# A change to a kernel

A Trainium2 kernel in raw Bass. Each change is traced through the code before it is run; then its result is given, and at the end why.

## The inputs

From the reference program:

~~~python
kernel_name = 'mk_adj_preln_d2_adj_r2_d3e357'
~~~

The reference program's inputs, by name, type and shape:

~~~text
x: float32 [128, 64, 256]
adj: int32 [128, 64, 64]
L0_gnn_attn_w: float32 [3, 512]
L0_gnn_attn_b: float32 [3]
L0_gnn_W1: float32 [3, 256, 1024]
L0_gnn_b1: float32 [3, 1024]
L0_gnn_W2: float32 [3, 1024, 256]
L0_gnn_b2: float32 [3, 256]
L0_gnn_g1: float32 [3, 256]
L0_gnn_beta1: float32 [3, 256]
L0_gnn_g2: float32 [3, 256]
L0_gnn_beta2: float32 [3, 256]
L1_gnn_weights: float32 [2, 256, 256]
L1_gnn_bias: float32 [16, 256]
~~~

## The kernel

This version passes the check below. Parts that the changes do not touch are left out, as marked.

~~~python
from contextlib import ExitStack
import concourse.bass as bass
from concourse import mybir
F32 = mybir.dt.float32
F16 = mybir.dt.float16
I32 = mybir.dt.int32
ALU = mybir.AluOpType
ACT = mybir.ActivationFunctionType
AX_X = mybir.AxisListType.X
P = 128
N = 64
D = 256
K = D // P
F = 4 * D
C = F // P
L = 3
LABELS = 16
R = 4
# ... lines 19 to 21 left out
RING = 4
# ... lines 23 to 25 left out
SA = 16.0
SP = 256.0
SW = 64.0
SL = 16.0
FFN_LAG = 3
class Unit:
    def __init__(self, B, j, units):
        self.B, self.j, self.units = B, j, units
        self.fixed = isinstance(B, int)
        self.p = j // TEAM % L
    def there(self):
        return not self.fixed or 0 <= self.B * TURN + self.j < self.units
    def group(self):
        return self.B * TEAM + (self.j // TURN * TEAM + self.j % TEAM)
    def turns_of_two(self):
        return self.B * (TEAM // 2) + ((self.j // TURN * TEAM + self.j % TEAM) // 2 + 1)
    def ends(self):
        return self.p == L - 1 and self.there()
    def starts(self):
        return self.p == 0 and self.there()
    def done(self, each, n=0):
        if not self.fixed:
            return self.B * (TURN * each) + (self.j * each + n)
        k = self.B * TURN + self.j
        return min(max(k, 0), self.units) * each + (n if self.there() else 0)
def gnn_block(nc, x, adj, adjt_g, attn_w, attn_b, w1, b1, w2, b2, g1, g1_row, beta1, beta1_row, g2, beta2, wl, lab, out):
# ... lines 52 to 56 left out
    with ctx:
        def sb(name, shape, dt=F32):
            return ctx.enter_context(nc.sbuf_tensor(name, shape, dt))
        def psum(name, shape, dt=F32):
            return ctx.enter_context(nc.psum_tensor(name, shape, dt))
        def sem(name):
            return ctx.enter_context(nc.semaphore(name))
        w1_hi = sb("w1_hi", [P, L, K, F], F16)
        w1_lo = sb("w1_lo", [P, L, K, F], F16)
        w2_hi = sb("w2_hi", [P, L, C, D], F16)
        w2_lo = sb("w2_lo", [P, L, C, D], F16)
        wl_hi = sb("wl_hi", [P, K, D], F16)
# ... lines 69 to 75 stand in the diff
        c1_r = sb("c1_r", [P, L, D])
        b2_r = sb("b2_r", [P, L, D])
        g2_r = sb("g2_r", [P, L, D])
        beta2_r = sb("beta2_r", [P, L, D])
        attn_r = sb("attn_r", [P, L, 2, D])
        attn_b_r = sb("attn_b_r", [P, L])
        g1_c = sb("g1_c", [P, L, K])
        g1_s = sb("g1_s", [P, L, K])
        beta1_c = sb("beta1_c", [P, L, K])
        b1_c = sb("b1_c", [P, L, C])
        b1_f = sb("b1_f", [P, L, C])
        ident = sb("ident", [P, P], F16)
        blocks = sb("blocks", [P, P])
        delta = sb("delta", [P, N])
        wl_eye = sb("wl_eye", [P, K, D])
        labels = sb("labels", [P, LABELS // 2])
# ... lines 92 to 98 stand in the diff
        off = [sb(f"off{i}", [P, R, N]) for i in range(TEAM)]
        xs = [sb(f"xs{i}", [P, R, D]) for i in range(3)]
        x_hi = sb("x_hi", [P, R, D], F16)
# ... lines 102 to 104 left out
        diag = sb("diag", [P, R, N])
        score = sb("score", [P, R, N])
        leaky = sb("leaky", [P, R, N])
        row_max = sb("row_max", [P, R])
        shifted = sb("shifted", [P, R, N])
        expd = sb("expd", [P, R, N])
        row_sum = sb("row_sum", [P, R])
        row_sum_s = sb("row_sum_s", [P, R])
        inv_sum = sb("inv_sum", [P, 2, R])
        p_hi = sb("p_hi", [P, R, P], F16)
        p_lo = sb("p_lo", [P, R, P], F16)
# ... lines 116 to 126 left out
        xn = y
# ... lines 128 to 133 left out
        shift = sb("shift", [P, 4, R])
        x2 = [sb(f"x2_{i}", [P, R, D]) for i in range(2)]
        r_hi = sb("r_hi", [P, R, D], F16)
# ... lines 137 to 155 stand in the diff
        adj_loaded = sem("adj_loaded")
        x_again_loaded = sem("x_again_loaded")
        adjt_loaded = sem("adjt_loaded")
        stored = sem("stored")
        masks = sem("masks")
        halves_set = sem("halves_set")
        c1_ready = sem("c1_ready")
        rows_scaled = sem("rows_scaled")
        g1s_ready = sem("g1s_ready")
        w1_hi_ready = sem("w1_hi_ready")
        w1_lo_ready = sem("w1_lo_ready")
        w2_hi_ready = sem("w2_hi_ready")
        w2_lo_ready = sem("w2_lo_ready")
        b1_summed = sem("b1_summed")
        b1_ready = sem("b1_ready")
# ... lines 171 to 178 left out
        in_ready = sem("in_ready")
# ... lines 180 to 188 left out
        exp_ready = sem("exp_ready")
        sum_ready = sem("sum_ready")
        sum_scaled = sem("sum_scaled")
        inv_ready = sem("inv_ready")
        p_hi_ready = sem("p_hi_ready")
        p_lo_ready = sem("p_lo_ready")
        p_turned = sem("p_turned")
# ... lines 196 to 221 left out
        xn_ready = sem("xn_ready")
        xg_ready = sem("xg_ready")
        x_ready = sem("x_ready")
        x_again_ready = sem("x_again_ready")
# ... lines 226 to 229 left out
        last_norm = sem("last_norm")
        r_hi_ready = sem("r_hi_ready")
        r_lo_ready = sem("r_lo_ready")
        r_turned = sem("r_turned")
        rt_ready = sem("rt_ready")
        adjt_h_ready = sem("adjt_h_ready")
        onehot_ready = sem("onehot_ready")
        counted = sem("counted")
        counts_ready = sem("counts_ready")
# ... lines 239 to 248 stand in the diff
            with eng.Fori(1, G // TEAM - 1) as B:
                for j in range(TURN):
                    body(B, j)
# ... lines 252 to 255 left out
        block = ctx.enter_context(nc.Block())
        def wait(eng, semaphore, value):
            if not isinstance(value, int) or value > 0:
# ... lines 259 to 275 stand in the diff
                sp.wait_ge(w2_lo_ready, L)
                sp.dma_start(stage2[:, 0:2 * K, :], wl).then_inc(stage2_in, 16)
                sp.dma_start(lab_f[:, :], lab).then_inc(lab_in, 16)
            def body(B, j):
                coming, e, v, a3 = (Unit(B, j + i, U) for i in (4, 3, -1, -3))
                if j == -BEFORE:
                    sp.dma_start(x_in[e.j % 2][:, :, :], x_g[0]).then_inc(x_loaded[e.j % 2], 16)
                if coming.starts():
                    n = coming.group()
                    wait(sp, in_ready, (n - 1) * R)
                    sp.dma_start(x_in[coming.j % 2][:, :, :], x_g[n]).then_inc(x_loaded[coming.j % 2], 16)
                if e.starts():
# ... lines 288 to 302 stand in the diff
                        sp.dma_start(adjt_in[s * N:(s + 1) * N, :], adjt_g[n]).then_inc(adjt_loaded, 16)
                if a3.ends():
                    g = a3.group()
                    sp.wait_ge(result_ready, g * 2 + 2)
                    sp.dma_start(out_g[g], result[:, :, :]).then_inc(stored, 16)
            program(sp, body)
            sp.wait_ge(stored, 16 * G)
        @block.gpsimd
        def _(pool):
# ... lines 312 to 320 left out
            nc.gpsimd.memset(p_hi[:, :, :], 0.0)
            nc.gpsimd.memset(p_lo[:, :, :], 0.0).then_inc(masks, 1)
            pool.wait_ge(masks, 1)
            mark(delta[:, :], [[-1, N]], 0).then_inc(masks, 1)
            pool.wait_ge(masks, 2)
            mark(delta[:, :], [[-1, N]], -N).then_inc(masks, 1)
# ... lines 327 to 339 stand in the diff
                nc.gpsimd.tensor_tensor(shift[:, ln, :], neg_mean[:, ln, :], rstd[:, ln, :], ALU.mult).then_inc(done, 1)
            def body(B, j):
                a2, v, now, w, e = (Unit(B, j + i, U) for i in (-2, -1, 0, 1, 3))
                if e.starts():
                    n = e.group()
                    pool.wait_ge(in_var, n * 2 + 2)
                    wait(pool, in_ready, n * R)
                    scale_and_shift(LN_IN, in_rstd, n * 2 + 1)
                if w.there():
# ... lines 349 to 354 stand in the diff
                    nc.gpsimd.tensor_tensor(x_again[:, :, :], x_again[:, :, :], rows_of(beta2_r, L - 1), ALU.add).then_inc(x_again_ready, 1)
                if w.there():
                    pool.wait_ge(u_var, w.done(2, 2))
# ... lines 358 to 360 left out
                    nc.gpsimd.tensor_tensor(hb[w.j % 2][:, :, :], h[:, :, :], rows_of(g1_r, w.p), ALU.mult).then_inc(hg_ready, 1)
                if v.there():
                    pool.wait_ge(y_var, v.done(2, 2))
                    scale_and_shift(LN_Y, y_rstd, v.done(2, 1))
                if w.there():
                    pool.wait_ge(hg_ready, w.done(1, 1))
                    nc.gpsimd.tensor_tensor(hb[w.j % 2][:, :, :], hb[w.j % 2][:, :, :], rows_of(c1_r, w.p), ALU.add).then_inc(hb_ready, 1)
                if a2.ends():
                    g = a2.group()
# ... lines 370 to 396 stand in the diff
                act.wait_ge(wl_steps, 2)
                nc.scalar.activation(wl_hi[:, :, :], wl_eye[:, :, :], ACT.Copy, scale=SL).then_inc(wl_hi_ready, 1)
                act.wait_ge(lab_in, 16)
# ... lines 400 to 409 stand in the diff
                            act.wait_ge(b1_ready, now.p + 1)
                        act.wait_ge(hidden, now.done(C, c + 1))
                        wait(act, act_lo_ready, now.done(C, c + 1 - RING))
                        nc.scalar.activation(act32[:, c % RING, :], ps_h[c % 2][:, :], ACT.Gelu, bias=b1_f[:, now.p, c:c + 1],
                                             scale=1.0 / (SA * SW)).then_inc(act_ready, 1)
                        act.wait_ge(act_ready, now.done(C, c + 1))
                        wait(act, second, now.done(2 * C, 2 * (c + 1 - RING)))
                        nc.scalar.activation(act_hi[:, c % RING, :], act32[:, c % RING, :], ACT.Copy, scale=SA).then_inc(act_hi_ready, 1)
                    if c == 0 and a3.ends():
                        g = a3.group()
                        act.wait_ge(counted, g + 1)
                        nc.scalar.activation(counts[:, :], ps_counts, ACT.Copy, scale=SL).then_inc(counts_ready, 1)
                    if c == 0 and w.there():
                        act.wait_ge(p_turned, w.done(1, 1))
                        wait(act, mixed, w.done(2))
                        nc.scalar.activation(pt[:, :, :, :].rearrange("p s r i -> p (s r i)"), ps_t[:, :],
                                             ACT.Copy).then_inc(pt_ready, 1)
                    if c == 1 and a3.ends():
                        g = a3.group()
                        act.wait_ge(r_turned, g * 2 + 1)
                        nc.scalar.activation(rt[:, 0, :, :], ps_s[:, :, :], ACT.Copy).then_inc(rt_ready, 1)
# ... lines 431 to 441 stand in the diff
                        act.wait_ge(u_rstd, w.done(2, 2))
                        for r in range(R):
                            nc.scalar.activation(h[:, r, :], u[:, r, :], ACT.Identity, bias=shift[:, LN_U, r:r + 1],
                                                 scale=rstd[:, LN_U, r:r + 1]).then_inc(h_ready, 1)
                    if c == 4 and s.there():
                        act.wait_ge(shift_ready, s.done(1, 1))
                        wait(act, p_lo_ready, s.done(2))
                        nc.scalar.activation(expd[:, :, :], shifted[:, :, :], ACT.Exp).then_inc(exp_ready, 1)
                    if c == 5 and v.there():
# ... lines 451 to 460 left out
                    if c in (1, 2) and e.starts():
                        n = e.group()
                        act.wait_ge(in_rstd, n * 2 + 2)
                        wait(act, u_ready, upto(now, R))
                        for r in HALVES[c - 1]:
                            nc.scalar.activation(xs[j % 3][:, r, :], x_in[e.j % 2][:, r, :], ACT.Relu, bias=shift[:, LN_IN, r:r + 1],
                                                 scale=rstd[:, LN_IN, r:r + 1]).then_inc(in_ready, 1)
                    if c == 7 and a2.ends():
                        g = a2.group()
                        act.wait_ge(last_rstd, g * 2 + 2)
                        wait(act, r_lo_ready, g)
# ... lines 472 to 477 stand in the diff
            dve.wait_ge(masks, 1)
            for s in range(2):
                rows = slice(s * N, (s + 1) * N)
                nc.vector.memset(blocks[rows, rows], 1.0)
                for l in range(LABELS // 2):
                    label = l + s * (LABELS // 2)
# ... lines 484 to 499 stand in the diff
                for s in range(2):
                    wait(dve, wl_steps, s)
                    nc.vector.tensor_tensor(wl_eye[:, :, :], wl_eye[:, :, :], both[:, :, s, :], ALU.add).then_inc(wl_steps, 1)
                dve.wait_ge(wl_hi_ready, 2)
                nc.vector.scalar_tensor_tensor(out=wl_lo[:, :, :], in0=wl_eye[:, :, :], scalar=SL, in1=wl_hi[:, :, :],
                                               op0=ALU.mult, op1=ALU.subtract).then_inc(wl_ready, 1)
                nc.vector.scalar_tensor_tensor(out=lab_lo[:, :], in0=lab_f[:, :], scalar=SL, in1=lab_hi[:, :],
                                               op0=ALU.mult, op1=ALU.subtract).then_inc(wl_ready, 1)
# ... lines 508 to 510 left out
            def aggregate(ln, mv_done, mv_value, var_done, eps=EPS, scale=1.0):
                for r in range(R):
                    nc.vector.bn_aggr(mv[:, ln, r, :], stats[:, ln, r, :]).then_inc(mv_done, 1)
                dve.wait_ge(mv_done, mv_value)
                nc.vector.tensor_scalar(var[:, ln, :], mv[:, ln, :, 1], eps, scale, ALU.add, ALU.mult).then_inc(var_done, 1)
# ... lines 516 to 539 stand in the diff
                                nc.vector.tensor_tensor_reduce(dots_junk[:, i, :], xs[s.j % 3][:, r, :], attn_r[:, s.p, i, :], 1.0 / SA,
                                                               attn_b_r[:, s.p:s.p + 1] if i == 0 else 0.0, ALU.mult, ALU.add,
                                                               s_ij[:, s.j % 2, i, r:r + 1]).then_inc(dots_ready, 1)
                    if c == 1 and s.there():
                        dve.wait_ge(dots_ready, s.done(2 * R, 2 * R))
# ... lines 545 to 557 stand in the diff
                        dve.wait_ge(inv_ready, w.done(1, 1))
                        for r in range(R):
                            if r % 2 == 0:
                                dve.wait_ge(mixed, w.done(2, r // 2 + 1))
                            nc.vector.scalar_tensor_tensor(out=u[:, r, :], in0=ps_a[r // 2][:, r % 2, :],
                                                           scalar=inv_sum[:, w.j % 2, r:r + 1], in1=xs[w.j % 3][:, r, :],
                                                           op0=ALU.mult, op1=ALU.add).then_inc(u_ready, 1)
                        dve.wait_ge(u_ready, w.done(R, R))
                        statistics(LN_U, u, u_stats)
# ... lines 567 to 573 stand in the diff
                                                           in1=hb[v.j % 2][:, 2 * i:2 * i + 2, :], op0=ALU.mult,
                                                           op1=ALU.add).then_inc(y_ready, 1)
                    if c == 3 and s.there():
                        dve.wait_ge(spread, s.done(1, 1))
                        dve.wait_ge(off_ready, s.group() + 1)
                        for r in range(R):
                            nc.vector.scalar_tensor_tensor(out=score[:, r, :], in0=ps_s32[:, r * N:(r + 1) * N],
                                                           scalar=s_ij[:, s.j % 2, 0, r:r + 1], in1=off[s.j % TEAM][:, r, :],
                                                           op0=ALU.add, op1=ALU.add).then_inc(scored, 1)
# ... lines 583 to 593 left out
                    if c == 4 and w.there():
                        dve.wait_ge(h_ready, w.done(R, R))
                        wait(dve, h_turned, w.done(2))
                        nc.vector.tensor_scalar(h_hi[:, :, :], h[:, :, :], SA, None, ALU.mult).then_inc(h_hi_ready, 1)
                        dve.wait_ge(h_hi_ready, w.done(1, 1))
                        nc.vector.scalar_tensor_tensor(out=h_lo[:, :, :], in0=h[:, :, :], scalar=SA, in1=h_hi[:, :, :],
                                                       op0=ALU.mult, op1=ALU.subtract).then_inc(h_lo_ready, 1)
                    if c == 5 and e.starts():
                        n = e.group()
                        dve.wait_ge(adj_loaded, n * 16 + 16)
                        nc.vector.tensor_tensor(adj_f[:, :, :], adj_in[:, :, :], delta[:, :].unsqueeze(1).to_broadcast([P, R, N]),
                                                ALU.add).then_inc(adj_f_ready, 1)
                        dve.wait_ge(adj_f_ready, n + 1)
# ... lines 607 to 613 stand in the diff
                        wait(dve, stored, g * 16)
                        i = c - 5
                        dve.wait_ge(mapped, g * 2 + i + 1)
# ... lines 617 to 649 stand in the diff
                        n = coming.group()
                        dve.wait_ge(x_loaded[coming.j % 2], coming.turns_of_two() * 16)
                        wait(dve, in_rstd, n * 2)
# ... lines 653 to 657 left out
                    if last_step:
                        dve.wait_ge(last_stats, a2.group() * R + R)
                    if entry_step:
                        dve.wait_ge(in_stats, coming.group() * R + R)
                    of, chunk = (v, C - 1) if c == 0 else (now, c - 1)
                    if of.there():
                        dve.wait_ge(act_hi_ready, of.done(C, chunk + 1))
                        nc.vector.scalar_tensor_tensor(out=act_lo[:, chunk % RING, :], in0=act32[:, chunk % RING, :], scalar=SA,
                                                       in1=act_hi[:, chunk % RING, :], op0=ALU.mult,
                                                       op1=ALU.subtract).then_inc(act_lo_ready, 1)
                    if tail_step:
                        aggregate(LN_Y, y_mv, v.done(R, R), y_var)
                    if mix_step:
                        aggregate(LN_U, u_mv, w.done(R, R), u_var, eps=EPS * SA ** 2)
                    if last_step:
# ... lines 673 to 688 stand in the diff
                for k in range(K):
                    for n, (a, b) in enumerate(((w1_hi, 0), (w1_hi, 1), (w1_lo, 0))):
                        mm = nc.tensor.matmul(ps_h[c % 2][:, :], a[:, v.p, k, c * P:(c + 1) * P], ht[v.j % 2][:, b, k, :],
                                              start=(k == 0 and n == 0), stop=(k == K - 1 and n == 2))
                mm.then_inc(hidden, 1)
            def second_product(v, c):
                pe.wait_ge(act_lo_ready, v.done(C, c + 1))
                for r in range(R):
                    if c == 0 and r % 2 == 0:
                        wait(pe, y_ready, v.done(2, r // 2 - 1))
                    for n, (a, b) in enumerate(((act_hi, w2_hi), (act_hi, w2_lo), (act_lo, w2_hi))):
                        mm = nc.tensor.matmul(ps_f[r // 2][:, r % 2, :], a[:, c % RING, r * P:(r + 1) * P], b[:, v.p, c, :],
                                              start=(c == 0 and r % 2 == 0 and n == 0), stop=(c == C - 1 and n == 2),
                                              skip_group_check=True)
                    if r % 2:
                        mm.then_inc(second, 1)
            def turn(to_hi, hi, to_lo, lo, done):
                for to, of in ((to_hi, hi), (to_lo, lo)):
                    for r in range(R):
                        for k in range(K):
                            mm = nc.tensor.transpose(to[:, k, r * P:(r + 1) * P], of[:, r, k * P:(k + 1) * P], ident[:, :])
                    mm.then_inc(done, 1)
            ps_t_k = ps_t[:, :].rearrange("p (k r) -> p k r", k=K)
            pe.wait_ge(masks, MASK_STEPS)
# ... lines 713 to 727 stand in the diff
                    if c == 0 and w.there():
                        pe.wait_ge(p_lo_ready, w.done(2, 2))
                        wait(pe, ht_ready, upto(now, 2))
                        for i, of in enumerate((p_hi, p_lo)):
                            for r in range(R):
                                mm = nc.tensor.transpose(ps_t[:, (i * R + r) * P:(i * R + r + 1) * P], of[:, r, :], ident[:, :])
                        mm.then_inc(p_turned, 1)
                    if c == 1 and a3.ends():
                        g = a3.group()
                        pe.wait_ge(r_lo_ready, g + 1)
                        wait(pe, ht_ready, upto(now, 2))
                        wait(pe, pt_ready, upto(w, 1))
                        turn(ps_s, r_hi, ps_t_k, r_lo, r_turned)
                    if c == 1 and w.there():
# ... lines 742 to 749 left out
                        for r in range(R):
                            for n, (a, b) in enumerate(((0, x_hi), (0, x_lo), (1, x_hi))):
                                mm = nc.tensor.matmul(ps_a[r // 2][:, r % 2, :], pt[:, a, r, :], b[:, r, :],
# ... lines 753 to 762 left out
                    if c in (3, 4) and a3.ends():
# ... lines 764 to 768 left out
                        for r in HALVES[c - 3]:
                            tile = slice(r * P, (r + 1) * P)
                            for n, (a, b) in enumerate(((0, wl_hi), (0, wl_lo), (1, wl_hi))):
                                for k in range(K):
# ... lines 773 to 775 left out
                            mm = nc.tensor.matmul(ps_a[r // 2][:, r % 2, :], counts[:, tile], lab_lo[:, :], start=False, stop=True)
                            if r % 2:
                                mm.then_inc(mapped, 1)
                    if c == 6 and w.there():
                        pe.wait_ge(h_lo_ready, w.done(1, 1))
                        wait(pe, scored, upto(s, R))
                        wait(pe, pt_ready, upto(w, 1))
# ... lines 783 to 788 stand in the diff
                            pe.wait_ge(result_ready, g * 2 - 1)
                        pe.wait_ge(onehot_ready, g * 2 + 2)
                        wait(pe, u_ready, upto(w, R))
                        for l in range(LABELS // 2):
                            mm = nc.tensor.matmul(ps_counts, pick[:, l, :], onehot[:, l, :],
                                                  start=(l == 0), stop=(l == LABELS // 2 - 1))
                        mm.then_inc(counted, 1)
                    if c < FFN_LAG and v.there():
                        second_product(v, c + C - FFN_LAG)
                    if c >= FFN_LAG and now.there():
                        second_product(now, c - FFN_LAG)
            program(pe, body)
def kernel(x, adj, L0_gnn_attn_w, L0_gnn_attn_b, L0_gnn_W1, L0_gnn_b1, L0_gnn_W2, L0_gnn_b2, L0_gnn_g1, L0_gnn_beta1,
# ... lines 802 to 810 left out
    def row(a):
# ... lines 812 to 838 left out
~~~

## The check

Each version is built for the chip and then run in the instruction-level simulator with its race detector on. The run must end, and the outputs must be finite and agree with the reference within bounds. A version can fail by a data race, a semaphore race, a deadlock, NaN or inf, wrong values, a read of memory that it has not written, or a refusal by the build. The simulator fills memory that was never written with NaN and refuses most reads of bytes that still belong to an earlier tile. The race detector takes semaphore waits and drains, with what follows from them, as order. Queue order serves between TensorE's matmuls and transposes, except in the row-tile case below; on another engine it does not order a compute instruction's write after an earlier compute instruction's read, whatever the distance. It also counts as data races, when nothing orders them, two engines on one PSUM bank and 32-partition quadrant, reads included; two matmuls from different row tiles of one tiling mode into one bank and quadrant; and two Pool instructions in which different Q7 cores both read or both write the same 16 partitions, the cores being counted from each operand's start partition. A wait on an engine's compute instruction covers its earlier compute instructions. Most reads of SBUF or PSUM bytes last written under another tensor's name are refused, padding included.

## Change 1, to the kernel above

~~~diff
--- before.py
+++ after.py
@@ -69,7 +69,7 @@
         wl_lo = sb("wl_lo", [P, K, D], F16)
         lab_hi = sb("lab_hi", [LABELS, D], F16)
         lab_lo = sb("lab_lo", [LABELS, D], F16)
-        stage1 = sb("stage1", [P, K, F])
+        stage1 = [sb(f"stage1_{i}", [P, K, F]) for i in range(2)]
         stage2 = sb("stage2", [P, C, D])
         lab_f = sb("lab_f", [LABELS, D])
         g1_r = sb("g1_r", [P, L, D])
@@ -92,7 +92,6 @@
         pick = sb("pick", [P, LABELS // 2, LABELS], F16)
         half = sb("half", [P, R])
         x_in = [sb(f"x_in{i}", [P, R, D]) for i in range(2)]
-        x_again = sb("x_again", [P, R, D])
         adj_in = sb("adj_in", [P, R, N], I32)
         adjt_in = sb("adjt_in", [P, ROWS], I32)
         adj_f = sb("adj_f", [P, R, N])
@@ -137,19 +136,23 @@
         r_lo = sb("r_lo", [P, R, D], F16)
         rt = sb("rt", [P, 2, K, ROWS], F16)
         adjt_h = sb("adjt_h", [P, ROWS], F16)
+        x_again = stage1[1][:, 0, :].rearrange("p (r d) -> p r d", r=R)
         onehot = stage2[:, :, :].bitcast(F16).rearrange("p l (s d) -> p (l s d)", s=2).rearrange("p (l r) -> p l r", r=ROWS)
         counts = sb("counts", [LABELS, ROWS], F16)
-        last_n = stage1[:, 0, :].rearrange("p (r d) -> p r d", r=R)
-        result = stage1[:, 1, :].rearrange("p (r d) -> p r d", r=R)
+        last_n = stage1[0][:, 0, :].rearrange("p (r d) -> p r d", r=R)
+        result = stage1[0][:, 1, :].rearrange("p (r d) -> p r d", r=R)
         ps_h = [psum(f"ps_h{i}", [P, ROWS]) for i in range(2)]
         ps_f = [psum(f"ps_f{i}", [P, 2, D]) for i in range(2)]
         ps_a = [psum(f"ps_a{i}", [P, 2, D]) for i in range(2)]
         ps_s = psum("ps_s", [P, K, ROWS], F16)
         ps_t = psum("ps_t", [P, 2 * ROWS], F16)
         ps_s32 = ps_s[:, :, :].rearrange("p k r -> p (k r)").bitcast(F32)
+        ps_b1 = (ps_f[0][:, 0, :], ps_f[1][:, 0, :], ps_h[1][:, :])
         ps_counts = ps_a[0][0:LABELS, :, :].rearrange("p s d -> p (s d)")
-        consts_in = sem("consts_in")
-        stage1_in = sem("stage1_in")
+        columns_in = sem("columns_in")
+        attn_in = sem("attn_in")
+        rows_in = sem("rows_in")
+        stage1_in = [sem(f"stage1_in{i}") for i in range(2)]
         stage2_in = sem("stage2_in")
         lab_in = sem("lab_in")
         x_loaded = [sem(f"x_loaded{i}") for i in range(2)]
@@ -239,10 +242,10 @@
         mapped = sem("mapped")
         result_ready = sem("result_ready")
         MASK_STEPS = 6
-        CONSTS = 10
         HALVES = (range(0, R // 2), range(R // 2, R))
         U = G * L
         BEFORE, AFTER = 3, 3
+        W1_SLOTS, W2_SLOTS, LAST_MAP_SLOT = {0: 1, 2: 2}, {1: 1, 3: 2}, 5
         def program(eng, body):
             for j in range(-BEFORE, TURN):
                 body(0, j)
@@ -259,17 +262,21 @@
                 eng.wait_ge(semaphore, value)
         @block.sync
         def _(sp):
-            def load_constants():
+            def load_columns():
                 for tile, row in ((g1_c, g1), (beta1_c, beta1), (b1_c, b1)):
-                    sp.dma_start(tile[:, :, :], row).then_inc(consts_in, 16)
-                sp.dma_start(attn_r[:, :, :, :].rearrange("p l s d -> p (l s d)"), attn_w.to_broadcast([P, L * 2 * D])).then_inc(consts_in, 16)
-                sp.dma_start(attn_b_r[:, :], attn_b.to_broadcast([P, L])).then_inc(consts_in, 16)
+                    sp.dma_start(tile[:, :, :], row).then_inc(columns_in, 16)
+            def load_attention():
+                sp.dma_start(attn_r[:, :, :, :].rearrange("p l s d -> p (l s d)"), attn_w.to_broadcast([P, L * 2 * D])).then_inc(attn_in, 16)
+                sp.dma_start(attn_b_r[:, :], attn_b.to_broadcast([P, L])).then_inc(attn_in, 16)
+            def load_rows():
                 for tile, row in ((g1_r, g1_row), (c1_r, beta1_row), (b2_r, b2), (g2_r, g2), (beta2_r, beta2)):
-                    sp.dma_start(tile[:, :, :].rearrange("p l d -> p (l d)"), row.to_broadcast([P, L * D])).then_inc(consts_in, 16)
-            def load_layer(l):
-                wait(sp, w1_lo_ready, K * l)
-                wait(sp, b1_summed, l)
-                sp.dma_start(stage1[:, :, :], w1[l].rearrange("(k p) f -> p k f", p=P)).then_inc(stage1_in, 16)
+                    sp.dma_start(tile[:, :, :].rearrange("p l d -> p (l d)"), row.to_broadcast([P, L * D])).then_inc(rows_in, 16)
+            def load_w1(l):
+                if l >= 2:
+                    sp.wait_ge(w1_lo_ready, K * (l - 1))
+                    sp.wait_ge(b1_summed, l - 1)
+                sp.dma_start(stage1[l % 2][:, :, :], w1[l].rearrange("(k p) f -> p k f", p=P)).then_inc(stage1_in[l % 2], 16)
+            def load_w2(l):
                 wait(sp, w2_lo_ready, l)
                 sp.dma_start(stage2[:, :, :], w2[l].rearrange("(c p) d -> p c d", p=P)).then_inc(stage2_in, 16)
             def load_last_map():
@@ -288,15 +295,22 @@
                     n = e.group()
                     wait(sp, adj_f_ready, n)
                     sp.dma_start(adj_in[:, :, :], adj_g[n]).then_inc(adj_loaded, 16)
-                if j == -BEFORE:
-                    load_constants()
-                if j < 0:
-                    load_layer(j + BEFORE)
-                if e.fixed and B == 0 and j == 0:
+                if j == -3:
+                    load_columns()
+                    load_attention()
+                    load_w1(0)
+                    load_w2(0)
+                    load_w1(1)
+                    load_rows()
+                if j == -2:
+                    load_w1(2)
+                if e.fixed and B == 0 and j in W2_SLOTS:
+                    load_w2(W2_SLOTS[j])
+                if e.fixed and B == 0 and j == LAST_MAP_SLOT:
                     load_last_map()
                 if v.ends():
                     n = v.group()
-                    wait(sp, x_ready, Unit(B, j - 2, U).done(1, 1))
+                    wait(sp, x_ready, Unit(B, j - 2, U).done(2, 2))
                     sp.dma_start(x_again[:, :, :], x_g[n]).then_inc(x_again_loaded, 16)
                     wait(sp, adjt_h_ready, n)
                     for s in range(2):
@@ -327,13 +341,9 @@
             mark(ident[:, :], [[-1, P]], 0).then_inc(masks, 1)
             mark(wl_eye[:, 0, :], [[-1, D]], 0).then_inc(masks, 1)
             mark(wl_eye[:, 1, :], [[-1, D]], P).then_inc(masks, 1)
-            pool.wait_ge(consts_in, 16 * CONSTS)
-            nc.gpsimd.tensor_tensor(c1_r[:, :, :], c1_r[:, :, :], b2_r[:, :, :], ALU.add).then_inc(c1_ready, 1)
-            pool.wait_ge(c1_ready, 1)
-            pool.wait_ge(rows_scaled, 2)
             pool.wait_ge(masks, MASK_STEPS)
-            def rows_of(tile, l):
-                return tile[:, l, :].unsqueeze(1).to_broadcast([P, R, D])
+            def rows_of(tile, l, tiles=R):
+                return tile[:, l, :].unsqueeze(1).to_broadcast([P, tiles, D])
             def scale_and_shift(ln, done, value):
                 nc.gpsimd.tensor_tensor(rstd[:, ln, :], var[:, ln, :], half[:, :], ALU.pow).then_inc(done, 1)
                 pool.wait_ge(done, value)
@@ -349,6 +359,11 @@
                     pool.wait_ge(x_hi_ready, w.done(1, 1))
                     wait(pool, mixed, w.done(2))
                     nc.gpsimd.tensor_tensor(x_lo[:, :, :], xs[w.j % 3][:, :, :], x_hi[:, :, :], ALU.subtract).then_inc(x_lo_ready, 1)
+                if j == -1:
+                    pool.wait_ge(rows_in, 16 * 5)
+                    nc.gpsimd.tensor_tensor(c1_r[:, :, :], c1_r[:, :, :], b2_r[:, :, :], ALU.add).then_inc(c1_ready, 1)
+                    pool.wait_ge(c1_ready, 1)
+                    pool.wait_ge(rows_scaled, 2)
                 if v.ends():
                     g = v.group()
                     pool.wait_ge(x_again_loaded, g * 16 + 16)
@@ -370,27 +385,30 @@
                     pool.wait_ge(last_var, g * 2 + 2)
                     scale_and_shift(LN_LAST, last_rstd, g * 2 + 1)
                 if v.there():
-                    pool.wait_ge(xn_ready, v.done(R, R))
                     if v.p < L - 1:
                         to, rest = xs[j % 3], rows_of(beta2_r, v.p)
                         wait(pool, u_ready, upto(now, R))
                     else:
                         to, rest = x2[v.j % 2], x_again[:, :, :]
                         wait(pool, result_ready, (v.group() - 1) * 2)
-                    nc.gpsimd.tensor_tensor(to[:, :, :], xn[:, :, :], rows_of(g2_r, v.p), ALU.mult).then_inc(xg_ready, 1)
-                    pool.wait_ge(xg_ready, v.done(1, 1))
-                    if v.p == L - 1:
-                        pool.wait_ge(x_again_ready, v.group() + 1)
-                    nc.gpsimd.tensor_tensor(to[:, :, :], to[:, :, :], rest, ALU.add).then_inc(x_ready, 1)
+                    for i in range(2):
+                        half_rows = slice(2 * i, 2 * i + 2)
+                        pool.wait_ge(xn_ready, v.done(R, R // 2 * (i + 1)))
+                        nc.gpsimd.tensor_tensor(to[:, half_rows, :], xn[:, half_rows, :], rows_of(g2_r, v.p, 2), ALU.mult).then_inc(xg_ready, 1)
+                        pool.wait_ge(xg_ready, v.done(2, i + 1))
+                        if v.p == L - 1 and i == 0:
+                            pool.wait_ge(x_again_ready, v.group() + 1)
+                        nc.gpsimd.tensor_tensor(to[:, half_rows, :], to[:, half_rows, :], rest[:, half_rows, :], ALU.add).then_inc(x_ready, 1)
             program(pool, body)
         @block.scalar
         def _(act):
-            def prepare(l):
+            def prepare_w1(l):
                 act.wait_ge(g1s_ready, 1)
-                act.wait_ge(stage1_in, 16 * (l + 1))
+                act.wait_ge(stage1_in[l % 2], 16 * (l // 2 + 1))
                 for k in range(K):
-                    nc.scalar.activation(w1_hi[:, l, k, :], stage1[:, k, :], ACT.Copy,
+                    nc.scalar.activation(w1_hi[:, l, k, :], stage1[l % 2][:, k, :], ACT.Copy,
                                          scale=g1_s[:, l, k:k + 1]).then_inc(w1_hi_ready, 1)
+            def prepare_w2(l):
                 act.wait_ge(stage2_in, 16 * (l + 1))
                 nc.scalar.activation(w2_hi[:, l, :, :], stage2[:, :, :], ACT.Copy, scale=SW).then_inc(w2_hi_ready, 1)
             def prepare_last():
@@ -400,10 +418,6 @@
                 nc.scalar.activation(lab_hi[:, :], lab_f[:, :], ACT.Copy, scale=SL).then_inc(wl_hi_ready, 1)
             def body(B, j):
                 a3, a2, v, now, w, s, e = (Unit(B, j + i, U) for i in (-3, -2, -1, 0, 1, 2, 3))
-                if j < 0:
-                    prepare(j + BEFORE)
-                if now.fixed and B == 0 and j == 1:
-                    prepare_last()
                 for c in range(C):
                     if now.there():
                         if now.fixed and c == 0:
@@ -431,11 +445,11 @@
                         act.wait_ge(r_turned, g * 2 + 2)
                         nc.scalar.activation(rt[:, 1, :, :].rearrange("p k r -> p (k r)"), ps_t[:, :],
                                              ACT.Copy).then_inc(rt_ready, 1)
-                    if c == 2 and s.there():
+                    if c == 1 and s.there():
                         if s.p == 0:
                             act.wait_ge(in_ready, s.group() * R + R)
                         else:
-                            act.wait_ge(x_ready, a2.done(1, 1))
+                            act.wait_ge(x_ready, a2.done(2, 2))
                         wait(act, mixed, s.done(2))
                         nc.scalar.activation(x_hi[:, :, :], xs[s.j % 3][:, :, :], ACT.Copy).then_inc(x_hi_ready, 1)
                     if c == 3 and w.there():
@@ -472,6 +486,19 @@
                         for r in range(R):
                             nc.scalar.activation(last_n[:, r, :], x2[a2.j % 2][:, r, :], ACT.Relu, bias=shift[:, LN_LAST, r:r + 1],
                                                  scale=rstd[:, LN_LAST, r:r + 1]).then_inc(last_norm, 1)
+                        act.wait_ge(last_norm, g * R + R)
+                        wait(act, r_turned, g * 2)
+                        nc.scalar.activation(r_hi[:, :, :], last_n[:, :, :], ACT.Copy).then_inc(r_hi_ready, 1)
+                    if c == 3 and j == -BEFORE:
+                        prepare_w1(0)
+                        prepare_w2(0)
+                    if c == 7 and now.fixed and B == 0:
+                        if j in W1_SLOTS:
+                            prepare_w1(W1_SLOTS[j])
+                        if j in W2_SLOTS:
+                            prepare_w2(W2_SLOTS[j])
+                        if j == LAST_MAP_SLOT:
+                            prepare_last()
             program(act, body)
         @block.vector
         def _(dve):
@@ -484,16 +511,20 @@
                     nc.vector.memset(labels[rows, l:l + 1], float(label))
                     set_last = nc.vector.memset(pick[rows, l, label:label + 1], 1.0)
             set_last.then_inc(halves_set, 1)
-            def prepare(l):
+            dve.wait_ge(masks, MASK_STEPS)
+            dve.wait_ge(halves_set, 1)
+            def prepare_w1(l):
                 for k in range(K):
                     dve.wait_ge(w1_hi_ready, K * l + k + 1)
-                    nc.vector.scalar_tensor_tensor(out=w1_lo[:, l, k, :], in0=stage1[:, k, :], scalar=g1_s[:, l, k:k + 1],
+                    nc.vector.scalar_tensor_tensor(out=w1_lo[:, l, k, :], in0=stage1[l % 2][:, k, :], scalar=g1_s[:, l, k:k + 1],
                                                    in1=w1_hi[:, l, k, :], op0=ALU.mult, op1=ALU.subtract).then_inc(w1_lo_ready, 1)
-                dve.wait_ge(b1_summed, l + 1)
-                nc.vector.tensor_tensor(b1_f[:, l, :], ps_f[0][:, 0, 0:C], b1_c[:, l, :], ALU.add).then_inc(b1_ready, 1)
+            def prepare_w2(l):
                 dve.wait_ge(w2_hi_ready, l + 1)
                 nc.vector.scalar_tensor_tensor(out=w2_lo[:, l, :, :], in0=stage2[:, :, :], scalar=SW, in1=w2_hi[:, l, :, :],
                                                op0=ALU.mult, op1=ALU.subtract).then_inc(w2_lo_ready, 1)
+            def prepare_b1(l):
+                dve.wait_ge(b1_summed, l + 1)
+                nc.vector.tensor_tensor(b1_f[:, l, :], ps_b1[l][:, 0:C], b1_c[:, l, :], ALU.add).then_inc(b1_ready, 1)
             def prepare_last():
                 dve.wait_ge(stage2_in, 16 * (L + 1))
                 both = stage2[:, 0:2 * K, :].rearrange("p (k s) o -> p k s o", s=2)
@@ -516,24 +547,46 @@
                 nc.vector.tensor_scalar(neg_mean[:, ln, :], mv[:, ln, :, 0], -1.0, None, ALU.mult).then_inc(var_done, 1)
             def body(B, j):
                 a3, a2, v, now, w, s, e = (Unit(B, j + i, U) for i in (-3, -2, -1, 0, 1, 2, 3))
-                if j < 0:
-                    if j == -BEFORE:
-                        dve.wait_ge(halves_set, 1)
-                        dve.wait_ge(masks, MASK_STEPS)
-                        dve.wait_ge(consts_in, 16 * CONSTS)
-                        nc.vector.tensor_scalar(g1_s[:, :, :], g1_c[:, :, :], SW, None, ALU.mult).then_inc(g1s_ready, 1)
-                        dve.wait_ge(g1s_ready, 1)
-                        for row in (g2_r, beta2_r):
-                            nc.vector.tensor_scalar(row[:, 0:L - 1, :], row[:, 0:L - 1, :], SA, None, ALU.mult).then_inc(rows_scaled, 1)
-                    prepare(j + BEFORE)
-                if now.fixed and B == 0 and j == 1:
-                    prepare_last()
                 for c in range(C):
+                    if c == 0 and a3.ends():
+                        g = a3.group()
+                        wait(dve, r_turned, g * 2)
+                        dve.wait_ge(r_hi_ready, g + 1)
+                        nc.vector.tensor_tensor(r_lo[:, :, :], last_n[:, :, :], r_hi[:, :, :], ALU.subtract).then_inc(r_lo_ready, 1)
+                    if c in (0, 4) and a2.ends():
+                        g = a2.group()
+                        if c == 0:
+                            dve.wait_ge(adjt_loaded, g * 32 + 32)
+                            nc.vector.tensor_copy(adjt_h[:, :], adjt_in[:, :]).then_inc(adjt_h_ready, 1)
+                            dve.wait_ge(adjt_h_ready, g + 1)
+                            wait(dve, counted, g)
+                        for l in range(LABELS // 4) if c == 0 else range(LABELS // 4, LABELS // 2):
+                            one = nc.vector.tensor_scalar(onehot[:, l, :], adjt_h[:, :], labels[:, l:l + 1], None, ALU.is_equal)
+                        one.then_inc(onehot_ready, 1)
+                    if c == 6 and s.there():
+                        dve.wait_ge(exp_ready, s.done(1, 1))
+                        wait(dve, p_turned, s.done(1))
+                        nc.vector.tensor_reduce(row_sum[:, :], expd[:, :, :], AX_X, ALU.add).then_inc(sum_ready, 1)
+                        for i in range(2):
+                            rows = slice(i * N, (i + 1) * N)
+                            nc.vector.tensor_scalar(p_hi[rows, :, rows], expd[rows, :, :], SP, None, ALU.mult).then_inc(p_hi_ready, 1)
+                        for i in range(2):
+                            rows = slice(i * N, (i + 1) * N)
+                            dve.wait_ge(p_hi_ready, s.done(2, i + 1))
+                            nc.vector.scalar_tensor_tensor(out=p_lo[rows, :, rows], in0=expd[rows, :, :], scalar=SP,
+                                                           in1=p_hi[rows, :, rows], op0=ALU.mult,
+                                                           op1=ALU.subtract).then_inc(p_lo_ready, 1)
+                        dve.wait_ge(sum_ready, s.done(1, 1))
+                        nc.vector.tensor_scalar(row_sum_s[:, :], row_sum[:, :], SP, None, ALU.mult).then_inc(sum_scaled, 1)
+                        dve.wait_ge(sum_scaled, s.done(1, 1))
+                        nc.vector.reciprocal(inv_sum[:, s.j % 2, :], row_sum_s[:, :]).then_inc(inv_ready, 1)
+                    if c == 0 and j == -2:
+                        dve.wait_ge(attn_in, 16 * 2)
                     if c in (0, 1) and s.there():
                         if s.p == 0:
-                            dve.wait_ge(in_ready, s.group() * R + R)
+                            dve.wait_ge(in_ready, s.group() * R + R // 2 * (c + 1))
                         else:
-                            dve.wait_ge(x_ready, a2.done(1, 1))
+                            dve.wait_ge(x_ready, a2.done(2, c + 1))
                         for r in HALVES[c]:
                             for i in range(2):
                                 wait(dve, dots_ready, s.done(2 * R, 2 * r + i - 1))
@@ -545,13 +598,6 @@
                         wait(dve, spread, s.done(1))
                         nc.vector.tensor_tensor(diag[:, :, :], delta[:, :].unsqueeze(1).to_broadcast([P, R, N]),
                                                 s_ij[:, s.j % 2, 1, :].unsqueeze(2).to_broadcast([P, R, N]), ALU.mult).then_inc(diag_ready, 1)
-                    if c == 0 and a3.ends():
-                        g = a3.group()
-                        dve.wait_ge(last_norm, g * R + R)
-                        wait(dve, r_turned, g * 2)
-                        nc.vector.tensor_copy(r_hi[:, :, :], last_n[:, :, :]).then_inc(r_hi_ready, 1)
-                        dve.wait_ge(r_hi_ready, g + 1)
-                        nc.vector.tensor_tensor(r_lo[:, :, :], last_n[:, :, :], r_hi[:, :, :], ALU.subtract).then_inc(r_lo_ready, 1)
                     mix_step = c == 2 and w.there()
                     if mix_step:
                         wait(dve, hg_ready, w.done(1))
@@ -567,7 +613,7 @@
                     tail_step = c == 3 and v.there()
                     if tail_step:
                         dve.wait_ge(hb_ready, v.done(1, 1))
-                        wait(dve, xg_ready, v.done(1))
+                        wait(dve, xg_ready, v.done(2))
                         for i in range(2):
                             dve.wait_ge(second, v.done(2 * C, 2 * C - 1 + i))
                             nc.vector.scalar_tensor_tensor(out=y[:, 2 * i:2 * i + 2, :], in0=ps_f[i][:, :, :], scalar=1.0 / (SA * SW),
@@ -607,7 +653,7 @@
                         nc.vector.tensor_scalar(off[e.j % TEAM][:, :, :], adj_f[:, :, :], 0.0, MASKED, ALU.is_le, ALU.mult).then_inc(off_ready, 1)
                     last_step = c == 5 and a2.ends()
                     if last_step:
-                        dve.wait_ge(x_ready, a2.done(1, 1))
+                        dve.wait_ge(x_ready, a2.done(2, 2))
                         statistics(LN_LAST, x2[a2.j % 2], last_stats)
                     if c in (5, 6) and a3.ends():
                         g = a3.group()
@@ -617,33 +663,6 @@
                         nc.vector.scalar_tensor_tensor(out=result[:, 2 * i:2 * i + 2, :], in0=ps_a[i][:, :, :],
                                                        scalar=1.0 / (SL * SL), in1=x2[a3.j % 2][:, 2 * i:2 * i + 2, :],
                                                        op0=ALU.mult, op1=ALU.add).then_inc(result_ready, 1)
-                    if c in (4, 7) and a2.ends():
-                        g = a2.group()
-                        if c == 4:
-                            dve.wait_ge(adjt_loaded, g * 32 + 32)
-                            nc.vector.tensor_copy(adjt_h[:, :], adjt_in[:, :]).then_inc(adjt_h_ready, 1)
-                            dve.wait_ge(adjt_h_ready, g + 1)
-                            wait(dve, counted, g)
-                        for l in range(LABELS // 4) if c == 4 else range(LABELS // 4, LABELS // 2):
-                            one = nc.vector.tensor_scalar(onehot[:, l, :], adjt_h[:, :], labels[:, l:l + 1], None, ALU.is_equal)
-                        one.then_inc(onehot_ready, 1)
-                    if c == 6 and s.there():
-                        dve.wait_ge(exp_ready, s.done(1, 1))
-                        wait(dve, p_turned, s.done(1))
-                        nc.vector.tensor_reduce(row_sum[:, :], expd[:, :, :], AX_X, ALU.add).then_inc(sum_ready, 1)
-                        for i in range(2):
-                            rows = slice(i * N, (i + 1) * N)
-                            nc.vector.tensor_scalar(p_hi[rows, :, rows], expd[rows, :, :], SP, None, ALU.mult).then_inc(p_hi_ready, 1)
-                        for i in range(2):
-                            rows = slice(i * N, (i + 1) * N)
-                            dve.wait_ge(p_hi_ready, s.done(2, i + 1))
-                            nc.vector.scalar_tensor_tensor(out=p_lo[rows, :, rows], in0=expd[rows, :, :], scalar=SP,
-                                                           in1=p_hi[rows, :, rows], op0=ALU.mult,
-                                                           op1=ALU.subtract).then_inc(p_lo_ready, 1)
-                        dve.wait_ge(sum_ready, s.done(1, 1))
-                        nc.vector.tensor_scalar(row_sum_s[:, :], row_sum[:, :], SP, None, ALU.mult).then_inc(sum_scaled, 1)
-                        dve.wait_ge(sum_scaled, s.done(1, 1))
-                        nc.vector.reciprocal(inv_sum[:, s.j % 2, :], row_sum_s[:, :]).then_inc(inv_ready, 1)
                     coming = Unit(B, j + 4, U) if c == 7 else e
                     entry_step = c == 7 and coming.starts() or j == -BEFORE and c == 0
                     if entry_step:
@@ -673,16 +692,36 @@
                         aggregate(LN_LAST, last_mv, a2.group() * R + R, last_var, scale=SL ** -2)
                     if entry_step:
                         aggregate(LN_IN, in_mv, coming.group() * R + R, in_var, scale=SA ** -2)
+                    if c == 3 and j == -BEFORE:
+                        dve.wait_ge(columns_in, 16 * 3)
+                        nc.vector.tensor_scalar(g1_s[:, :, :], g1_c[:, :, :], SW, None, ALU.mult).then_inc(g1s_ready, 1)
+                        dve.wait_ge(g1s_ready, 1)
+                        prepare_w1(0)
+                    if c == 3 and j == -2:
+                        prepare_b1(0)
+                        prepare_w2(0)
+                        prepare_b1(1)
+                    if c == 4 and j == -1:
+                        dve.wait_ge(rows_in, 16 * 5)
+                        for row in (g2_r, beta2_r):
+                            nc.vector.tensor_scalar(row[:, 0:L - 1, :], row[:, 0:L - 1, :], SA, None, ALU.mult).then_inc(rows_scaled, 1)
+                        prepare_b1(2)
+                    if c == 7 and now.fixed and B == 0:
+                        if j in W1_SLOTS:
+                            prepare_w1(W1_SLOTS[j])
+                        if j in W2_SLOTS:
+                            prepare_w2(W2_SLOTS[j])
+                        if j == LAST_MAP_SLOT:
+                            prepare_last()
             program(dve, body)
         @block.tensor
         def _(pe):
             def prepare(l):
-                pe.wait_ge(consts_in, 16 * CONSTS)
-                pe.wait_ge(stage1_in, 16 * (l + 1))
-                wait(pe, b1_ready, l)
+                pe.wait_ge(columns_in, 16 * 3)
+                pe.wait_ge(stage1_in[l % 2], 16 * (l // 2 + 1))
                 for c in range(C):
                     for k in range(K):
-                        mm = nc.tensor.matmul(ps_f[0][:, 0, c:c + 1], stage1[:, k, c * P:(c + 1) * P], beta1_c[:, l, k:k + 1],
+                        mm = nc.tensor.matmul(ps_b1[l][:, c:c + 1], stage1[l % 2][:, k, c * P:(c + 1) * P], beta1_c[:, l, k:k + 1],
                                               start=(k == 0), stop=(k == K - 1))
                 mm.then_inc(b1_summed, 1)
             def first_product(v, c):
@@ -713,15 +752,13 @@
             pe.wait_ge(halves_set, 1)
             def body(B, j):
                 a3, a2, v, now, w, s, e = (Unit(B, j + i, U) for i in (-3, -2, -1, 0, 1, 2, 3))
-                if j < 0:
-                    prepare(j + BEFORE)
                 for c in range(C):
                     if now.there():
                         if c == 0:
                             pe.wait_ge(ht_ready, now.done(2, 2))
                             if now.fixed and B == 0:
-                                pe.wait_ge(w1_lo_ready, K * L)
-                                pe.wait_ge(w2_lo_ready, L)
+                                pe.wait_ge(w1_lo_ready, K * (now.p + 1))
+                                pe.wait_ge(w2_lo_ready, now.p + 1)
                                 pe.wait_ge(b1_ready, L)
                         wait(pe, act_ready, now.done(C, c - 1))
                         first_product(now, c)
@@ -783,6 +820,8 @@
                         if a3.ends():
                             pe.wait_ge(rt_ready, a3.group() * 2 + 2)
                         turn(ps_s, h_hi, ps_t_k, h_lo, h_turned)
+                    if (j, c) in ((-3, 3), (-2, 3), (-1, 3)):
+                        prepare(j + 3)
                     if c == 7 and a2.ends():
                         g = a2.group()
                         if a3.ends():
~~~

### Trace

1. Hunks in order.
- `stage1` becomes two [P, K, F] buffers.
- `x_again` becomes a view of `stage1[1]`; `last_n` and `result` become views of `stage1[0]`.
- `ps_b1` names `ps_f[0]`, `ps_f[1]` and `ps_h[1]`.
- `consts_in` splits into `columns_in`, `attn_in` and `rows_in`; `stage1_in` becomes a pair.
- SP: loads are split, with w1 in j = -3 and -2, w2 in slots 1 and 3, the last map in slot 5.
- Pool: the `c1_r` sum and the `rows_scaled` wait move from the preamble into body j = -1; the g2/beta2 work runs in halves, so `xg_ready` and `x_ready` count two per unit.
- ACT: the prepares move into c = 3 and c = 7; x_hi moves from c = 2 to c = 1; r_hi moves here from DVE.
- DVE: r_lo, onehot and softmax blocks move up; the prepares move into steps; row scaling goes to the end of c = 4 at j = -1.
- PE: `prepare(j + 3)` runs at c = 3; the weight waits become per layer.

2. Constants. `x_ready` of a2 (j-2) feeds s (j+2) one layer later, and `xs[j % 3]` written for unit j-1 serves that next unit, so TEAM is 4 and TURN is 12. Unit 0 is w at j = -1, s at j = -2, e at j = -3.

3. Space. `stage1` grows by 2·1024·4 = 8192 bytes per partition and `x_again` gives back 4·256·4 = 4096. Net growth is 4096. Several allocations are left out, so the total cannot be formed.

4. Is the double buffer reloaded early? `load_w1(2)` waits `w1_lo_ready` ≥ 2 and `b1_summed` ≥ 1. The two w1_lo steps follow ACT's w1_hi reads, and `b1_summed` follows PE's read of `stage1[0]`. Readers wait 16·(l // 2 + 1): 16, 16, 32, on separate semaphores. The three readers of the old contents are all covered.

5. Is `x_again` written while `stage1[1]` is still read? Its first load is at j = 9 (v = unit 8), behind `x_ready` of unit 7. PE needs `w1_lo_ready` ≥ 4 for unit 4, which follows both reads by ACT and DVE, and needs `b1_ready` ≥ 3 before unit 0. Unit 7's result descends from these. For later loads, `Unit(B, j - 2, U).done(2, 2)` counts both half adds of the previous unit. It is the same tensor name, so no foreign bytes are read.

6. Half counts. Pool's i = 0 raises `x_ready` to 2k+1 and i = 1 to 2k+2. DVE waits `a2.done(2, c + 1)` before the matching `HALVES[c]`, and ACT and LN_LAST wait `done(2, 2)`. The tail waits `xg_ready` at `v.done(2)`, both earlier multiplies. On entry `in_ready` +2 then +4 matches one increment per row. Counts agree.

7. r_hi on ACT: `r_turned` ≥ 2g covers PE's old reads of r_hi, and that follows the old r_lo. DVE's r_lo waits `r_hi_ready` ≥ g+1, which follows `last_norm`. The next last_n write waits `r_lo_ready` ≥ g. Closed by these three waits.

8. Prologue at j = -3. DVE's entry step at c = 0 gives `in_var`; Pool answers with `in_rstd`; ACT fills xs at c = 1 and 2. DVE at c = 3 waits `columns_in` ≥ 48, sets `g1s_ready`, then waits w1_hi; ACT at c = 3 supplies it. PE's `prepare(0)` runs at c = 3. Nothing here waits for row constants. At j = -2 DVE takes `attn_in` ≥ 32, the dots of unit 0, `prepare_b1(0)`, `prepare_w2(0)` and `prepare_b1(1)`; each producer is earlier on its own queue.

9. j = -1 on Pool. After x_lo of unit 0 the queue meets `if j == -1:` with `pool.wait_ge(rows_in, 16 * 5)`, which five SP loads satisfy; the c1 add; `pool.wait_ge(c1_ready, 1)`; and `pool.wait_ge(rows_scaled, 2)`. Who raises `rows_scaled`? The printed code has only the DVE loop over `(g2_r, beta2_r)`, under `if c == 4 and j == -1:`. The old increments at j = -3 were removed.

10. Can DVE reach that loop? Its c = 4 body first meets `if c == 4 and w.there():` with `dve.wait_ge(h_ready, w.done(R, R))`. At j = -1, w is unit 0, `there()` is true, and the value is 0·4 + 4 = 4. The scaling stands at the end of the same c = 4 pass, after the aggregates, so it is behind this wait.

11. Who raises `h_ready`? ACT's four `activation(h[:, r, :], ...)` under its unit-0 c = 3 block, behind `act.wait_ge(u_rstd, w.done(2, 2))`, value 2. They read `shift[:, LN_U, ...]` and `rstd[:, LN_U, ...]`. Those tiles are written by Pool's `scale_and_shift`, whose two instructions each increment the semaphore passed in. The LN_U call itself falls in the left-out lines after `pool.wait_ge(u_var, w.done(2, 2))`, which stands after the j = -1 block in the same body.

12. Could Pool pass ahead? The Trainium skill gives GpSimd a strict FIFO queue, and an explicit wait holds what follows it in the stream. So `u_rstd` cannot rise before `rows_scaled` reaches 2. The cycle is Pool (`rows_scaled` ≥ 2) → DVE (`h_ready` ≥ 4) → ACT (`u_rstd` ≥ 2) → Pool. No earlier unit has raised `h_ready` or `u_rstd`: unit 0 is the first. In the old text the scaling ran on DVE at j = -3 ahead of any such wait.

13. Does DVE get to c = 4 without another fault? At c = 2 it needs `mixed`: PE has `pt_ready` from ACT c = 0 and x_lo, which Pool issues before its block. `prepare(2)` at (-1, 3) writes `ps_h[1]`, unused before unit 0. `prepare(0)` and `prepare(1)` write different banks, each read only after `b1_summed` ≥ l+1. No race appears in the printed prologue.

14. Other moves, briefly. onehot at c = 0 waits `counted` ≥ g, from PE's c = 7 of an earlier step, whose printed needs are earlier DVE work. x_hi at c = 1 waits `mixed` from PE's c = 1; PE's mixing waits are left out.

15. Weighing. The wait cycle at j = -1 holds on every schedule and is met before any unit finishes. The unseen part is the LN_U call, fixed by the tiles ACT reads. A space refusal cannot be excluded but nothing printed shows one. The forecast is a deadlock: Pool, DVE and ACT stall in the last prologue step, and PE then waits at c = 6 for `h_lo_ready`.

Verdict before the run: it deadlocks (chance of passing: 3 in 100).

### Result

The version deadlocked.

~~~text
DeadlockException: Deadlock detected!
simulate(): machine quiescent with 16 timeline(s) still parked — deadlock:
  core 0 I-10265: parked on SemWait { wait: SyncWait { sync_type: semaphore, id: 160, ant_name: Some("h_lo_ready"), wait_mode: sem_ge_imm, wait_value: Some(1), wait_reg: None }, receive_overhead_ns: 12 }
  core 0 I-1676: parked on SemWait { wait: SyncWait { sync_type: semaphore, id: 157, ant_name: Some("u_rstd"), wait_mode: sem_ge_imm, wait_value: Some(2), wait_reg: None }, receive_overhead_ns: 8 }
  core 0 I-387: parked on SemWait { wait: SyncWait { sync_type: semaphore, id: 116, ant_name: Some("rows_scaled"), wait_mode: sem_ge_imm, wait_value: Some(2), wait_reg: None }, receive_overhead_ns: 8 }
  core 0 I-5284: parked on SemWait { wait: SyncWait { sync_type: semaphore, id: 158, ant_name: Some("h_ready"), wait_mode: sem_ge_imm, wait_value: Some(4), wait_reg: None }, receive_overhead_ns: 7 }
[cut]
~~~

## Trying a fix

Steps 9 to 12 found it. The message parks I-387 on `rows_scaled` 2 (Pool), I-1676 on `u_rstd` 2 (ACT), I-5284 on `h_ready` 4 (DVE); I-10265, `h_lo_ready` 1, is PE behind them. The message is cut. The Pool wait must follow LN_U.

~~~diff
--- before.py
+++ after.py
@@ -364,5 +364,4 @@
                     nc.gpsimd.tensor_tensor(c1_r[:, :, :], c1_r[:, :, :], b2_r[:, :, :], ALU.add).then_inc(c1_ready, 1)
                     pool.wait_ge(c1_ready, 1)
-                    pool.wait_ge(rows_scaled, 2)
                 if v.ends():
                     g = v.group()
@@ -381,4 +380,6 @@
                     pool.wait_ge(hg_ready, w.done(1, 1))
                     nc.gpsimd.tensor_tensor(hb[w.j % 2][:, :, :], hb[w.j % 2][:, :, :], rows_of(c1_r, w.p), ALU.add).then_inc(hb_ready, 1)
+                if j == -1:
+                    pool.wait_ge(rows_scaled, 2)
                 if a2.ends():
                     g = a2.group()
~~~

Pool now raises `u_rstd` for unit 0 before it waits; ACT makes `h`, DVE passes `h_ready` 4 and scales the rows. The first reads of scaled `g2_r` and `beta2_r` come at j = 0, still behind `rows_scaled`. The `c1_r` sum needs only `rows_in`. No count or space changes. A later race or stall that the deadlock hid remains possible, chiefly through left-out lines in the moved blocks; the printed counts show none. Chance of passing: 83 in 100.

The patched version passed the check.

The run confirms the cure within the simulator's check; the patched version was not run on a chip. Every load split and moved block of the change stays. The try puts the first reads of the scaled rows at j = 0, but on Pool v is first unit 0 at j = 1, so they come there, still behind the wait. All of Pool's work from j = 0 on waits for the scaling, though only the g2 multiplies and the beta2 adds of the first two layers read the scaled rows; the wait could stand just ahead of them. "The Pool wait must follow LN_U" is too strong, since breaking another link of the cycle would also serve. That LN_U call is in left-out lines. No run tested the other hunks alone.

## Why change 1 failed

The rule comes from the code: a queue stops at a wait for as long as the increment stands behind another stopped queue. Before the change the scaling ran on DVE at `j == -BEFORE`, ahead of any unit's waits, so Pool's preamble wait could always be met. The Trainium skill's page on debugging hangs names unsatisfiable waits as a hang cause, so a chip would hang too (not run).

The trace in hindsight. Steps 9 to 12 decided it, by naming the sole producer of `rows_scaled` and closing the cycle. The message confirms those waits, and step 15's "PE then waits at c = 6 for `h_lo_ready`" fits its remaining printed line. Step 1 leaves out `load_w2(0)` at j = -3. TEAM and TURN in step 2 were inferred from indices, as their definitions are left out. The LN_U call in step 11 and the mixing waits in step 14 also rested on left-out lines; the parked `u_rstd` wait supports the former. The open space doubt is settled: the program was built and simulated. The failing run got past the reload of step 4, since PE passes `prepare(2)` before its c = 6 wait, but it stopped before most of what steps 5 to 7 and 14 clear. The patched version keeps all these moves and passed.

To carry over. When a wait or the increment that it needs is moved, find every increment of the semaphore. Check that the producer reaches the increments that the wait counts without waiting, directly or through other queues, on anything the waiting queue does after the wait.
